# A change to a kernel

A Trainium2 kernel in raw Bass. Each change is traced through the code before it is run; then its result is given, and at the end why.

## The inputs

From the reference program:

~~~python
kernel_name = 'mk_perceiver_d2_seqx_r8_f1fff7'
~~~

The reference program's inputs, by name, type and shape:

~~~text
x: float32 [2, 128, 256]
ctx_2048: float32 [2, 2048, 256]
mask_BxS2_bk0: bool [2, 2048]
L0_attn_A_log: float32 [256, 16]
L0_attn_D: float32 [256]
L0_attn_W_xproj: float32 [288, 256]
L0_ffn_W: float32 [256, 256]
L0_ffn_bias: float32 [256]
L0_ffn_rw1: float32 [64, 256]
L0_ffn_rb1: float32 [64]
L0_ffn_rw2: float32 [32, 64]
L0_ffn_rb2: float32 [32]
L0_ffn_A: float32 [16, 16, 256]
L0_ffn_B: float32 [16, 256, 16]
L0_ffn_gates: float32 [16]
L1_attn_Wq: float32 [256, 2048]
L1_attn_bq: float32 [2048]
L1_attn_Wc: float32 [256, 1]
L1_attn_bc: float32 [1]
L1_attn_Wk: float32 [256, 128]
L1_attn_bk: float32 [128]
L1_attn_Wv: float32 [256, 128]
L1_attn_bv: float32 [128]
L1_attn_Wlk: float32 [256, 2048]
L1_attn_blk: float32 [2048]
L1_attn_Wlv: float32 [256, 2048]
L1_attn_blv: float32 [2048]
L1_attn_qn_w: float32 [128]
L1_attn_kn_w: float32 [128]
L1_attn_sink_k: float32 [16, 128]
L1_attn_sink_v: float32 [16, 128]
L1_attn_Wo: float32 [2048, 256]
L1_attn_bo: float32 [256]
L1_ffn_W1: float32 [8, 256, 512]
L1_ffn_b1: float32 [8, 512]
L1_ffn_W2: float32 [8, 512, 512]
L1_ffn_b2: float32 [8, 512]
L1_ffn_W3: float32 [8, 512, 256]
L1_ffn_b3: float32 [8, 256]
L1_ffn_Wg: float32 [256, 8]
L1_ffn_bg: float32 [8]
~~~

## The kernel

This version passes the check below. Parts that the changes do not touch are left out, as marked.

~~~python
import math
from contextlib import ExitStack
import numpy as np
import concourse.bass as bass
from concourse import mybir
F32 = mybir.dt.float32
F32R = mybir.dt.float32r
BF16 = mybir.dt.bfloat16
U32 = mybir.dt.uint32
U8 = mybir.dt.uint8
ALU = mybir.AluOpType
ACT = mybir.ActivationFunctionType
X_AXIS = mybir.AxisListType.X
P = 128
NB = 2
D = 256
KD = D // P
KEYS = 2048
NCH = KEYS // P
H0, HD0 = 16, 16
HPG = 4
NHG = H0 // HPG
NG = NB * NHG
HALF_K = KEYS // 2
REP = 12
PARTS = 6
QROWS = PARTS * HD0
SROWS = QROWS + 2
VW = 32
MASKED0 = -10000.0
HIDE = -1.0e30
NS = 16
MAX_AT = [0, 0, 1, 2, 3, 4, 4, 5, 6, 7, 8, 8, 9, 10, 11, 12]
SPREAD_AT = [(5, c) for c in range(8, 15)] + [(6, c) for c in (0, 1, *range(4, 11))]
NE0, RANK, HID0 = 16, 16, 64
NH, HD, BLK, NC = 16, 128, 16, 8
SW = P + NC + 1
ROPE = 64
HALF = ROPE // 2
PROJECTIONS = ([(0, j, n) for j in range(2) for n in range(4)] + [(0, 2, 0), (0, 2, 1)]
               + [(1, j, n) for j in range(2) for n in range(4)] + [(0, 2, 2), (0, 2, 3)] + [(1, 2, n) for n in range(4)])
NE, FF = 8, 512
MF = FF // P
W1, W2, W3 = KD * FF, MF * FF, MF * D
RAW = 4
def view(region, start, words, dtype=F32):
    part = region[:, start:start + words]
    return part if dtype == F32 else part.bitcast(dtype)
def perceiver_program(nc, io, out):
    ctx = ExitStack()
    sems = {}
    with ctx:
        def sb(name, shape, dt=F32):
            return ctx.enter_context(nc.sbuf_tensor(name, shape, dt))
        def S(name):
            if name not in sems:
                sems[name] = ctx.enter_context(nc.semaphore(name))
            return sems[name]
        with nc.sbuf_tensor("reg_a", [P, 16384], F32) as reg_a, nc.sbuf_tensor("reg_b", [P, 26112], F32) as reg_b:
            pass
        part_a = sb("part_a", [P, 16384], F32R)
        part_b = sb("part_b", [P, 26112], F32R)
        ctxT = reg_a[:, 0:8192].rearrange("p (b h k) -> p b h k", b=NB, h=KD)
        ctxN = reg_a[:, 8192:16384].rearrange("p (b c d) -> p b c d", b=NB, c=NCH)
        kS = [view(reg_b, 4096 * i, 4096, BF16).rearrange("p (j k) -> p j k", j=HPG) for i in range(3)]
        ctxK = reg_a[:, 0:8192].rearrange("p (b j k) -> p b j k", b=NB, j=HPG)
        part_at = [((reg_b, 12288), (reg_b, 14336), (reg_b, 16384)), ((reg_a, 0), (reg_a, 2048), (reg_b, 18432))]
        ks3 = [[view(r, a, 2048, BF16).rearrange("p (j k) -> p j k", j=HPG) for r, a in ats] for ats in part_at]
        va = [reg_b[:, 20480 + 2048 * i:20480 + 2048 * (i + 1)].rearrange("p (c j w) -> p c j w", c=NCH, j=HPG)
              for i in range(2)]
        pT = [reg_b[:, 24576 + 512 * i:24576 + 512 * (i + 1)] for i in range(3)]
        bc_row = [reg_b[:, a:a + 4096].rearrange("p (n l) -> p n l", n=2 * NS) for a in (12288, 0)]
# ... lines 73 to 77 left out
        p3 = [reg_b[:, 16384 + 2048 * b:16384 + 2048 * (b + 1)] for b in range(NB)]
        p3T = [reg_b[:, 20480 + 2048 * b:20480 + 2048 * (b + 1)].rearrange("p (c q) -> p c q", c=NCH)
               for b in range(NB)]
        roped = reg_b[:, 16384:18432].rearrange("p (h d) -> p h d", h=NH)
# ... lines 82 to 91 left out
        def weights_of(region, at, gap):
            one = region[:, at:at + W1].rearrange("p (k n) -> p k n", k=KD)
            two = region[:, at + gap * W1:at + gap * W1 + W2].rearrange("p (k n) -> p k n", k=MF)
            three = region[:, at + gap * (W1 + W2):at + gap * (W1 + W2) + W3].rearrange("p (k n) -> p k n", k=MF)
            return one, two, three
# ... lines 97 to 144 left out
        rec = [sb(f"rec{b}", [P, H0]) for b in range(NB)]
        o_sb = sb("o_sb", [P, P])
        wx = sb("wx", [P, KD, D + 3 * 2 * NS])
        a_log = sb("a_log", [P, KD, NS])
# ... lines 149 to 202 left out
        ps = ctx.enter_context(nc.psum_tensor("ps", [P, 8, 512], F32))
        score_a = [ps[:, 0:2, :], ps[:, 2:4, :]]
        score_b = [ps[:, 4, :], ps[:, 5, :]]
        def bank(b, i, cols=512):
            return ps[:, 4 * b + i, 0:cols]
        side = ps[:, 6, 256:512]
        def bankb(i):
            return ps[:, i, :].bitcast(BF16)
        block = ctx.enter_context(nc.Block())
        @block.sync
        def _(sp):
            def load(dst, src, name):
                sp.dma_start(dst, src).then_inc(S(name), 16)
# ... lines 216 to 221 left out
            for i in range(3):
                load(kS[i][QROWS:SROWS, :, :], io["ones"].rearrange("r (j k) -> r j k", j=HPG), "ones_in")
            for g in range(NG):
                b, hg = divmod(g, NHG)
                if g >= 3:
                    sp.wait_ge(S("pv_done"), NCH * (g - 2))
                for part, at in enumerate(((0, 3, 5), (1, 4), (2,))):
                    sp.wait_ge(S(f"k{part + 1}_done"), 2 * (b + 1))
                    for t in at:
                        for half in range(2):
                            row = 32 * hg + HD0 * half
                            sp.dma_start(kS[g % 3][HD0 * t:HD0 * (t + 1), :, HALF_K * half:HALF_K * (half + 1)],
                                         ks3[b][part][row:row + HD0, :, :]).then_inc(S(f"kS_in{g % 3}"), 16)
                if g == 0:
                    load(ctxN[:, 0, :, :], io["ctx"][0].rearrange("(c p) d -> p c d", p=P), "ctxN_in0")
# ... lines 237 to 311 left out
        def _(pool):
            def inv_sqrt(t, b):
                pool.wait_ge(S(f"ln_var{b}"), t + 1)
                pool.tensor_tensor(rstd[b][:, :], var_eps[b][:, :], neg_half, ALU.pow).then_inc(S(f"ln_rstd{b}"), 1)
# ... lines 316 to 324 left out
            def state_input(b, h):
                pool.wait_ge(S("dtx_done"), b + 1)
                pool.wait_ge(S("bc_sb"), (8, 20)[b])
                pool.tensor_tensor(state[b][:, h], tmp[b][:, h * P:(h + 1) * P].unsqueeze(1).to_broadcast([P, NS, P]),
                                   bc_row[b][:, 0:NS, :], ALU.mult).then_inc(S("dbx_done"), 1)
            def decay_exponent(h):
                pool.wait_ge(S("ea_done"), 1)
                pool.wait_ge(S("kS_in1"), 16 * REP * 3)
                pool.wait_ge(S("dtx_done"), 1)
                pool.tensor_tensor(decay[0][:, h], dt[0][:, P * h:P * (h + 1)].unsqueeze(1).to_broadcast([P, NS, P]),
                                   ea[:, h, :].unsqueeze(2).to_broadcast([P, NS, P]), ALU.mult)\
                    .then_inc(S("dta_done"), 1)
            for g in range(NG):
                b, hg = divmod(g, NHG)
                if hg == 0:
                    pool.wait_ge(S(f"ctxN_in{b}"), 16)
# ... lines 341 to 359 left out
            def rotated_inv_rms(b, j):
                pool.wait_ge(S("ms_done"), 2 * b + j + 1)
                pool.tensor_tensor(rms[b][:, 16 + 32 * j:32 + 32 * j], rms[b][:, 32 * j:16 + 32 * j],
                                   neg_half.to_broadcast([P, NH]), ALU.pow).then_inc(S("qkrstd_done"), 1)
            def compressed_inv_rms(b):
                pool.wait_ge(S("cms_done"), b + 1)
                pool.tensor_tensor(comp[b][0:NC, 40:41], comp[b][0:NC, 39:40], neg_half[0:NC, :], ALU.pow)\
                    .then_inc(S("crstd_done"), 1)
            def compressed_values(b):
                pool.wait_ge(S("x_done1"), 4)
                pool.wait_ge(S("qkrstd_done"), (2, 4)[b])
                pool.tensor_copy(cvs[32 * b:32 * b + NC, :, :],
                                 ckv[b][:, HD:2 * HD].unsqueeze(1).to_broadcast([NC, NH, HD])).then_inc(S("cvs_done"), 1)
# ... lines 373 to 383 left out
            def round_weights(e, i, name):
                pool.tensor_copy(high[e % 2][i], raw[e % RAW][i]).then_inc(S(name), 1)
# ... lines 386 to 402 left out
        def _(sc):
            steps = [0]
            def link(ins):
                steps[0] += 1
                ins.then_inc(S("act_step"), 1)
                sc.wait_ge(S("act_step"), steps[0])
            def transposed_x(t, b):
                sc.wait_ge(S(f"xT_ps{b}"), t)
                src = side if (t, b) == (1, 0) else bank(b, 0, D)
                sc.copy(xT[b], src.rearrange("p (k q) -> p k q", k=KD)).then_inc(S(f"xT_sb{b}"), 1)
            def key_part1(n):
                b, pair = divmod(n, 2)
                if b == 1:
                    sc.wait_ge(S("k3_done"), 2)
                sc.wait_ge(S(f"ctxK_in{n}"), 16)
                sc.copy(ks3[b][0][:, 2 * pair:2 * pair + 2, :], ctxK[:, b, 2 * pair:2 * pair + 2, :])\
                    .then_inc(S("k1_done"), 1)
            def key_part2(n):
                b, pair = divmod(n, 2)
                sc.wait_ge(S("kres_done"), n + 1)
                sc.copy(ks3[b][1][:, 2 * pair:2 * pair + 2, :], ctxK[:, b, 2 * pair:2 * pair + 2, :])\
                    .then_inc(S("k2_done"), 1)
            key_part1(0)
# ... lines 426 to 428 left out
            for b in range(NB):
                sc.wait_ge(S("qT_ps"), b + 1)
                for i in range(2):
                    sc.copy(qT[b][0:QROWS, 8 * i:8 * i + 8, :],
                            bankb(2 * b + i)[0:QROWS, :].rearrange("p (h q) -> p h q", h=8))\
                        .then_inc(S("qT_sb"), 1)
            def max_rows(g):
                b, hg = divmod(g, NHG)
                sc.wait_ge(S("nmT_ready"), g + 1)
                sc.copy(qT[b][QROWS:SROWS, HPG * hg:HPG * (hg + 1), :],
                        bankb(6)[0:2, 0:HPG * P].rearrange("p (j q) -> p j q", j=HPG)).then_inc(S("nm_rows"), 1)
            key_part1(2)
            key_part1(3)
            def weigh_masked(b):
                sc.wait_ge(S("e_arg"), b + 1)
                sc.activation(e_val[b][:, :], e_arg[b][:, :], ACT.Exp).then_inc(S("e_val"), 1)
            def copy_z(b):
                sc.wait_ge(S("z_ready"), b + 1)
                sc.copy(dt[b][:, :], (side, bank(1, 1, D))[b]).then_inc(S("z_sb"), 1)
            def softplus_exp(b):
                sc.wait_ge(S("z_abs"), b + 1)
                link(sc.activation(tmp[b][:, :], tmp[b][:, :], ACT.Exp, scale=-1.0))
            def softplus_log(b):
                sc.activation(tmp[b][:, :], tmp[b][:, :], ACT.Ln, bias=1.0).then_inc(S("log_done"), 1)
            def bc_copy(b, i):
                sc.wait_ge(S("bc_ps"), 16 * b + i + 1)
                rows = (2, 4)[b]
                src = side if b == 0 else bank(1, 2 + i % 2)
                sc.copy(bc_row[b][:, rows * i:rows * (i + 1), :], src.rearrange("p (n l) -> p n l", n=rows))\
                    .then_inc(S("bc_sb"), 1)
            def decay_exp(b, h):
                sc.wait_ge(S("dta_done"), KD * b + h + 1)
                sc.activation(decay[b][:, h], decay[b][:, h], ACT.Exp, scale=-1.0).then_inc(S("decay_done"), 1)
            def hidden_exp(b):
                sc.wait_ge(S("hid_lin"), b + 1)
                sc.activation(tmp2[b][0:HID0, 0:P], tmp[b][0:HID0, 0:P], ACT.Exp, scale=-1.0)\
                    .then_inc(S("hid_exp"), 1)
            def gap_exp(b):
                sc.wait_ge(S("gap_done"), b + 1)
                sc.activation(small[b][:, 1:2], small[b][:, 0:1], ACT.Exp).then_inc(S("gap_exp"), 1)
            def wxaT(b):
                sc.wait_ge(S("wxaT_ps"), b + 1)
                sc.copy(tmp2[b][:, :], bank(b, 0, D)).then_inc(S("wxaT_sb"), 1)
            def exp3(b):
                sc.wait_ge(S("m3_done"), b + 1)
                sc.activation(p3[b].rearrange("p (i k) -> p i k", i=4), ps[:, 4 * b:4 * b + 4, :], ACT.Exp,
                              bias=m3[b][:, 1:2], scale=1.0 / 16.0, accum_out=m3[b][:, 2:3])\
                    .then_inc(S("p3_done"), 1)
            def p3_columns(b, i):
                sc.wait_ge(S("p3T_ps"), 4 * b + i + 1)
                sc.copy(p3T[b][:, 4 * i:4 * i + 4, :],
                        bank(b, i).rearrange("p (c q) -> p c q", c=4)).then_inc(S("p3T_sb"), 1)
            def state_rates():
                sc.wait_ge(S("ssm_in"), 32)
                sc.activation(ea[:, :, :], a_log[:, :, :], ACT.Exp).then_inc(S("ea_done"), 1)
            beside = {(3, 9): [(state_rates,)], (4, 1): [(weigh_masked, 0)], (4, 10): [(transposed_x, 1, 0)],
                      (4, 12): [(copy_z, 0)], (5, 0): [(softplus_exp, 0)], (5, 1): [(softplus_log, 0)], (6, 2): [(decay_exp, 0, 0)],
                      (6, 6): [(decay_exp, 0, 1)],
                      (7, 11): [(transposed_x, 2, 0)], (7, 13): [(hidden_exp, 0)]}
            for i, (g, c) in enumerate(SPREAD_AT):
                beside.setdefault((g, c + 1), []).append((bc_copy, 0, i))
            max_rows(0)
            for g in range(NG):
                for c in range(NCH):
                    n = NCH * g + c
                    if (g, c) in beside:
                        for step in beside[g, c]:
                            step[0](*step[1:])
                    if g >= 1 and c == 3:
                        sc.wait_ge(S("oT_ready"), g)
                        pb, pg = divmod(g - 1, NHG)
                        sc.copy(o_all[pb][:, pg], ps[:, 6, 0:2 * P].rearrange("p (u j w) -> p u j w", u=2, j=HPG))\
                            .then_inc(S("o_all"), 1)
                    sc.wait_ge(S("score_b"), n + 1)
                    if n >= 3:
                        sc.wait_ge(S("pv_done"), n - 2)
                    sc.activation(pT[n % 3], score_b[n % 2], ACT.Exp).then_inc(S("exp_done"), 1)
                if g + 1 < NG:
                    max_rows(g + 1)
                sc.wait_ge(S("pv_done"), NCH * (g + 1))
                sc.copy(o_sb[:, :], ps[:, 7, 0:P]).then_inc(S("o_sb"), 1)
            sc.wait_ge(S("oT_ready"), NG)
            sc.copy(o_all[1][:, NHG - 1], ps[:, 6, 0:2 * P].rearrange("p (u j w) -> p u j w", u=2, j=HPG))\
                .then_inc(S("o_all"), 1)
            def projected(b, j, quarters=range(4)):
                for n in quarters:
                    sc.wait_ge(S("proj_ps"), PROJECTIONS.index((b, j, n)) + 1)
                    sc.copy((qf, kf, lv)[j][b][:, 4 * n:4 * n + 4, 0:HD],
                            bank(b, n % 2).rearrange("p (h d) -> p h d", h=4)).then_inc(S("proj_sb"), 1)
            def square(b, j):
                sc.wait_ge(S("proj_sb"), PROJECTIONS.index((b, j, 3)) + 1)
                if j == 1:
                    sc.wait_ge(S("q_roped"), b + 1)
                elif b > 0:
                    sc.wait_ge(S("k_roped"), b)
                sc.activation(squares, (qf, kf)[j][b][:, :, 0:HD], ACT.Square).then_inc(S("sq_done"), 1)
            def rotated_columns(b, j):
                for i in range(4):
                    sc.wait_ge(S("qkT_ps"), 8 * b + 4 * j + i + 1)
                    sc.copy((qf, kf)[j][b][:, 4 * i:4 * i + 4, 0:HD],
                            bank(b, 2 + i % 2).rearrange("p (h d) -> p h d", h=4)).then_inc(S("qkT_sb"), 1)
            def block_exp(b):
                sc.wait_ge(S("c_shift"), b + 1)
                sc.activation(ckr[b][0:1, :], ckr[b][0:1, :], ACT.Exp).then_inc(S("c_exp"), 1)
            def block_columns(b):
                sc.wait_ge(S("entT_ps"), b + 1)
                sc.copy(comp[b][:, 0:2 * NC], bank(b, 2, 2 * NC)).then_inc(S("entT_sb"), 1)
            def key_tail(b):
                sc.wait_ge(S("ckT_ps"), b + 1)
                sc.copy(comp[b][:, 16:16 + NC], bank(b, 3, NC)).then_inc(S("ckT_sb"), 1)
                sc.wait_ge(S("ckT_sb"), b + 1)
                sc.copy(kf[b][:, :, HD:HD + NC], comp[b][:, 16:16 + NC].unsqueeze(1).to_broadcast([P, NH, NC]))\
                    .then_inc(S("kT_tail"), 1)
                sc.copy(kf[b][:, :, HD + NC:SW], sinkT.unsqueeze(2)).then_inc(S("kT_tail"), 1)
            def weights(n):
                g, b = divmod(n, NB)
                sc.wait_ge(S("nb_done"), n + 1)
                for j in range(HPG):
                    s = ps[:, 4 * b + j // 2, 256 * (j % 2):256 * (j % 2) + SW]
                    scale = rms[b][:, 16 + HPG * g + j:17 + HPG * g + j]
                    sc.activation(pr[b][:, j, 0:P], s[:, 0:P], ACT.Exp, bias=att[b][:, 8 + j:9 + j],
                                  scale=scale, accum_out=att[b][:, 16 + j:17 + j]).then_inc(S("pr_exp"), 1)
                    sc.activation(pr[b][:, j, P:SW], s[:, P:SW], ACT.Exp, bias=att[b][:, 12 + j:13 + j],
                                  scale=scale, accum_out=att[b][:, 20 + j:21 + j]).then_inc(S("pr_exp"), 1)
# ... lines 553 to 606 left out
            def weight_columns(n):
                b = n % NB
                sc.wait_ge(S("prT_ps"), n + 1)
                sc.copy(prT[b], bank(b, 2).rearrange("p (j q) -> p j q", j=HPG)).then_inc(S("prT_sb"), 1)
                sc.copy(pcT[b][32 * b:32 * b + NC + 1, :, :],
                        bank(b, 3)[0:NC + 1, :].rearrange("p (j q) -> p j q", j=HPG)).then_inc(S("prT_sb"), 1)
            for n in range(NB * NHG):
# ... lines 614 to 622 left out
            def hidden(e, layer):
                for m in range(MF):
                    n = MF * e + m + 1
                    sc.wait_ge(S(f"h{layer + 1}_ps"), n)
                    sc.activation(hid[layer][:, m, :], ps[:, 2 + m, 0:NB * P], ACT.Gelu,
                                  bias=(b1, b2)[layer][:, e, m:m + 1]).then_inc(S(f"h{layer + 1}_sb"), 1)
                    sc.wait_ge(S(f"h{layer + 1}_sb"), n)
                    sc.copy(hid_high[layer][:, m, :], hid[layer][:, m, :]).then_inc(S(f"h{layer + 1}_high"), 1)
            for e in range(NE):
                hidden(e, 0)
                if e + 1 < NE:
                    if e >= 1:
                        sc.wait_ge(S("h2_ps"), MF * e)
                    sc.wait_ge(S(f"expert_in{(e + 1) % RAW}"), 48 * ((e + 1) // RAW + 1))
                    sc.copy(high[(e + 1) % 2][1], raw[(e + 1) % RAW][1]).then_inc(S("w2_high"), 1)
                hidden(e, 1)
                if e == 0:
                    sc.wait_ge(S("combT_ps"), 1)
                    sc.copy(combT, ps[0:NE, 0, 0:NB * P]).then_inc(S("combT_sb"), 1)
        @block.tensor
        def _(pe):
            def x_to_columns(t, b):
                pe.wait_ge(S(f"xn_done{b}"), t + 1)
                dst = side if (t, b) == (1, 0) else bank(b, 0, D)
                for k in range(KD):
                    mm = pe.transpose(dst[:, k * P:(k + 1) * P], xn[b][:, k * P:(k + 1) * P], ident)
                mm.then_inc(S(f"xT_ps{b}"), 1)
            pe.wait_ge(S("const_in"), 32)
            for b in range(NB):
# ... lines 652 to 655 left out
                mm.then_inc(S("qT_ps"), 1)
            def scores_for_max(g, part):
                b, hg = divmod(g, NHG)
                j, quarter = divmod(part, 4)
                m = 8 * g + part // 2
                i = part % 2
                if part == 0:
                    pe.wait_ge(S(f"kS_in{g % 3}"), 16 * REP * (g // 3 + 1))
                    pe.wait_ge(S("qT_sb"), 4)
                if m >= 2 and i == 0:
                    pe.wait_ge(S("max_done"), m - 1)
                q = qT[b][0:QROWS, HPG * hg + j, :]
                k = kS[g % 3][0:QROWS, j, 512 * quarter:512 * (quarter + 1)]
                if quarter < 3:
                    mm = pe.matmul(score_a[m % 2][:, i, :], q, k, start=True, stop=True)
                else:
                    pe.matmul(score_a[m % 2][:, i, 0:384], q, k[:, 0:384], start=True, stop=True)
                    pe.matmul(score_a[m % 2][:, i, 384:512], q, k[:, 384:512], start=True, stop=False)
                    mm = pe.matmul(score_a[m % 2][:, i, 384:512], identb, hide_q, start=False, stop=True)
                if i == 1:
                    mm.then_inc(S("score_a"), 1)
            def max_to_rows(g):
                b, hg = divmod(g, NHG)
                pe.wait_ge(S("nm_done"), g + 1)
                if g >= 2:
                    pe.wait_ge(S("o_all"), g - 1)
                for j in range(HPG):
                    mm = pe.transpose(bankb(6)[0:2, P * j:P * (j + 1)], nm[b][:, HPG * hg + j, :], identb)
                mm.then_inc(S("nmT_ready"), 1)
            def scores_shifted(g, c):
                b, hg = divmod(g, NHG)
                n = NCH * g + c
                if c == 0:
                    pe.wait_ge(S("nm_rows"), g + 1)
                    pe.wait_ge(S("ones_in"), 48)
                if n >= 2:
                    pe.wait_ge(S("exp_done"), n - 1)
                last = c == NCH - 1
                for j in range(HPG):
                    cols = score_b[n % 2][:, P * j:P * (j + 1)]
                    if last:
                        pe.matmul(cols, identb, hide_k, start=True, stop=False)
                    mm = pe.matmul(cols, kS[g % 3][0:SROWS, j, P * c:P * (c + 1)], qT[b][0:SROWS, HPG * hg + j, :],
                                   start=not last, stop=True)
                mm.then_inc(S("score_b"), 1)
            def values(g, c):
                n = NCH * g + c
                if c == 0:
                    pe.wait_ge(S("va_ready"), g + 1)
                    pe.wait_ge(S("ones_set"), 3)
                    if g >= 1:
                        pe.wait_ge(S("o_sb"), g)
                pe.wait_ge(S("exp_done"), n + 1)
                for j in range(HPG):
                    mm = pe.matmul(ps[VW * j:VW * (j + 1), 7, 0:P], va[g % 2][:, c, j, :], pT[n % 3][:, P * j:P * (j + 1)],
                                   start=c == 0, stop=c == NCH - 1)
                mm.then_inc(S("pv_done"), 1)
            def outputs_to_rows(g):
                pe.wait_ge(S("o_sb"), g + 1)
                if g + 1 < NG:
                    pe.wait_ge(S("nm_rows"), g + 2)
                pe.transpose(ps[:, 6, 0:P], o_sb[:, :], ident)
                pe.matmul(ps[:, 6, P:2 * P], later, va[g % 2][:, NCH - 1].rearrange("p j w -> p (j w)"),
                          start=True, stop=True).then_inc(S("oT_ready"), 1)
            def step_sizes(b):
                pe.wait_ge(S("ssm_in"), 32)
                pe.wait_ge(S(f"xT_sb{b}"), 1)
                z = (side, bank(1, 1, D))[b]
                for h in range(KD):
                    for k in range(KD):
                        mm = pe.matmul(z[:, P * h:P * (h + 1)], wx[:, k, P * h:P * (h + 1)], xT[b][:, k, :],
                                       start=k == 0, stop=k == KD - 1)
                mm.then_inc(S("z_ready"), 1)
            def state_maps(b):
                pe.wait_ge(S("z_sb"), b + 1)
                bc = (side[0:96, 0:P], ps[0:96, 5, 256:256 + P])[b]
                for k in range(KD):
                    mm = pe.matmul(bc, wx[:, k, D:D + 3 * 2 * NS], xT[b][:, k, :],
                                   start=k == 0, stop=k == KD - 1)
                mm.then_inc(S("bc_rows"), 1)
            def spread(b, i):
                pe.wait_ge(S("bc_split"), b + 1)
                if b == 0 and i >= 1:
                    pe.wait_ge(S("bc_sb"), i)
                if b == 1 and i >= 2:
                    pe.wait_ge(S("bc_sb"), 16 + i - 1)
                rows = (2, 4)[b]
                dst = side if b == 0 else bank(1, 2 + i % 2)
                for r in range(rows):
                    n = rows * i + r
# ... lines 746 to 748 left out
            def sum_states(b, h):
                pe.wait_ge(S("hc_done"), KD * b + h + 1)
                for n in range(NS):
                    mm = pe.matmul(bank(b, 0)[:, P * h:P * (h + 1)], state[b][:, h, n, :], ident, start=n == 0, stop=n == NS - 1)
                if h == KD - 1:
                    mm.then_inc(S("y_ps"), 1)
            def lora_products(b):
                pe.wait_ge(S("lora_in"), 128)
                pe.wait_ge(S(f"xT_sb{b}"), 2)
                for k in range(KD):
                    mm = pe.matmul(bank(b, 1)[0:HID0, 0:P], rw1[:, k, :], xT[b][:, k, :], start=k == 0, stop=k == KD - 1)
                mm.then_inc(S("hid_ps"), 1)
                for k in range(KD):
                    mm = pe.matmul(bank(b, 2, D), xT[b][:, k, :], w_lora[:, k, D:2 * D], start=k == 0, stop=k == KD - 1)
                mm.then_inc(S("xa_ps"), 1)
            def lora_logits(b):
                pe.wait_ge(S("hid_sb"), b + 1)
                pe.matmul(bank(b, 3)[:, 0:NE0], tmp[b][0:HID0, P:2 * P], rw2[:, :], start=True, stop=True)\
                    .then_inc(S("logit_ps"), 1)
                for k in range(KD):
                    pe.matmul(bank(b, 1, D), xT[b][:, k, :], w_lora[:, k, 0:D], start=k == 0, stop=False)
            def lora_columns(b):
                pe.wait_ge(S("wxa_done"), b + 1)
                for k in range(KD):
                    mm = pe.transpose(bank(b, 0)[:, k * P:(k + 1) * P], tmp[b][:, k * P:(k + 1) * P], ident)
                mm.then_inc(S("wxaT_ps"), 1)
            def lora_up(b):
                pe.wait_ge(S("wxaT_sb"), b + 1)
                for k in range(KD):
                    mm = pe.matmul(bank(b, 1, D), tmp2[b][:, k * P:(k + 1) * P], w_up[:, k, :], start=False,
                                   stop=k == KD - 1)
                mm.then_inc(S("lora_ps"), 1)
            def scores3(b, part):
                if part == 0:
                    pe.wait_ge(S("mask_row"), 2)
                    pe.wait_ge(S(f"xT_sb{b}"), 3)
                    pe.wait_ge(S(f"x_done{b}"), 3)
                    pe.wait_ge(S(f"ctxT_in{b}"), 16)
                for i in range(2 * part, 2 * part + 2):
                    for k in range(KD):
                        pe.matmul(bank(b, i), xT[b][:, k, :], ctxT[:, b, k, 512 * i:512 * (i + 1)],
                                  start=k == 0, stop=False)
                    mm = pe.matmul(bank(b, i), onesb[0:1, :], mask_row[0:1, KEYS * b + 512 * i:KEYS * b + 512 * (i + 1)],
                                   start=False, stop=True)
                if part == 1:
                    mm.then_inc(S("s3_ps"), 1)
            def p3_to_columns(b):
                pe.wait_ge(S("p3_done"), b + 1)
                for i in range(4):
                    for c in range(4):
                        mm = pe.transpose(bank(b, i)[:, P * c:P * (c + 1)],
                                          p3[b][:, P * (4 * i + c):P * (4 * i + c + 1)], ident)
                    mm.then_inc(S("p3T_ps"), 1)
            def outputs3(b):
                for c in range(NCH):
                    if c % 4 == 0:
                        pe.wait_ge(S("p3T_sb"), 4 * b + c // 4 + 1)
                    mm = pe.matmul(bank(b, 0, D), p3T[b][:, c, :], ctxN[:, b, c, :], start=c == 0, stop=c == NCH - 1)
                mm.then_inc(S("o3_ps"), 1)
            def misc_read(name, count):
                pe.wait_ge(S(name), count)
            beside = {(4, 9): [(misc_read, "o_all", 4), (x_to_columns, 1, 0)], (4, 11): [(step_sizes, 0)],
                      (5, 4): [(misc_read, "o_all", 5), (state_maps, 0)], (6, 4): [(misc_read, "o_all", 6)],
                      (7, 0): [(sum_states, 0, 0)], (7, 4): [(sum_states, 0, 1)], (7, 9): [(x_to_columns, 2, 0)],
                      (7, 11): [(lora_products, 0)], (7, 15): [(lora_logits, 0)]}
            for i, at in enumerate(SPREAD_AT):
                beside.setdefault(at, []).append((spread, 0, i))
            read_before_rows = {5: ("z_sb", 1), 6: ("bc_sb", 7), 7: ("bc_sb", 16)}
            read_before_outputs = {5: ("bc_sb", 9)}
            for part in range(16):
                scores_for_max(0, part)
            max_to_rows(0)
            for g in range(NG):
                for c in range(NCH):
                    scores_shifted(g, c)
                    if c == NCH - 1 and g + 1 < NG:
                        if g + 1 in read_before_rows:
                            misc_read(*read_before_rows[g + 1])
                        max_to_rows(g + 1)
                    if c > 0:
                        values(g, c - 1)
                    if c == 2 and g >= 1:
                        if g - 1 in read_before_outputs:
                            misc_read(*read_before_outputs[g - 1])
                        outputs_to_rows(g - 1)
                    if g + 1 < NG:
                        for part in range(16):
                            if MAX_AT[part] == c:
                                scores_for_max(g + 1, part)
                    if (g, c) in beside:
                        for step in beside[g, c]:
                            step[0](*step[1:])
                values(g, NCH - 1)
            outputs_to_rows(NG - 1)
            def projection(b, j, quarters=range(4)):
                pe.wait_ge(S(f"xT_sb{b}"), 4)
                pe.wait_ge(S(f"wqkv_in{j}"), 64)
                for n in quarters:
                    at = PROJECTIONS.index((b, j, n))
                    before = [i for i in range(at) if PROJECTIONS[i][0] == b and PROJECTIONS[i][2] % 2 == n % 2]
                    if before:
                        pe.wait_ge(S("proj_sb"), before[-1] + 1)
                    pe.matmul(bank(b, n % 2), onesb[32 * j:32 * j + 3, :], bias3[32 * j:32 * j + 3, 512 * n:512 * (n + 1)],
                              start=True, stop=False)
                    for i in range(KD):
                        mm = pe.matmul(bank(b, n % 2), xT[b][:, i, :], w_qkv[:, j, i, 512 * n:512 * (n + 1)],
                                       start=False, stop=i == KD - 1)
                    mm.then_inc(S("proj_ps"), 1)
            def rotated_to_columns(b, j):
                pe.wait_ge(S(("q_roped", "k_roped")[j]), b + 1)
                for i in range(4):
                    if i >= 2 or j == 1:
                        pe.wait_ge(S("qkT_sb"), 8 * b + 4 * j + i - 1)
                    for c in range(4):
                        mm = pe.transpose(bank(b, 2 + i % 2)[:, P * c:P * (c + 1)], roped[:, 4 * i + c, :], ident)
                    mm.then_inc(S("qkT_ps"), 1)
            def block_scores(b):
                pe.wait_ge(S("tab_in"), 224)
                pe.wait_ge(S(f"xT_sb{b}"), 4)
                for k in range(KD):
                    mm = pe.matmul(bank(b, 2)[0:1, 0:P], w_c[:, k:k + 1], xT[b][:, k, :], start=k == 0, stop=k == KD - 1)
                mm.then_inc(S("c_ps"), 1)
            def block_column(b):
                pe.wait_ge(S("c_soft"), b + 1)
                pe.matmul(bank(b, 3)[:, 0:1], ckr[b][0:1, :], ident[0:1, 0:1], start=True, stop=True)\
                    .then_inc(S("ccol_ps"), 1)
            def block_entries(b):
                pe.wait_ge(S("in_blk"), b + 1)
                for k in range(KD):
                    mm = pe.matmul(bank(b, 2)[:, NC * k:NC * (k + 1)], xn[b][:, P * k:P * (k + 1)],
                                   comp[b][:, 24:24 + NC], start=True, stop=True)
                mm.then_inc(S("entT_ps"), 1)
            def compressed(b):
                pe.wait_ge(S("entT_sb"), b + 1)
                for k in range(KD):
                    mm = pe.matmul(bank(b, 3)[0:NC, 0:2 * HD], comp[b][:, NC * k:NC * (k + 1)], wkv[:, k, :],
                                   start=k == 0, stop=k == KD - 1)
                mm.then_inc(S("ckv_ps"), 1)
            def compressed_key_columns(b):
                pe.wait_ge(S("ck_roped"), b + 1)
                pe.wait_ge(S("qkT_sb"), (8, 12)[b])
                pe.transpose(bank(b, 3)[:, 0:NC], ckr[b][:, :], ident[0:NC, 0:NC]).then_inc(S("ckT_ps"), 1)
            def scores4(n):
                g, b = divmod(n, NB)
                if g >= 1:
                    pe.wait_ge(S("pr_exp"), 8 * (n - NB + 1))
                for j in range(HPG):
                    h = HPG * g + j
                    s = ps[:, 4 * b + j // 2, 256 * (j % 2):256 * (j % 2) + SW]
                    pe.matmul(s, qf[b][:, h, :], kf[b][:, h, :], start=True, stop=False)
                    mm = pe.matmul(s, identb, hide_s, start=False, stop=True)
                mm.then_inc(S("s4_ps"), 1)
# ... lines 901 to 961 left out
            def weights_to_columns(n):
                g, b = divmod(n, NB)
                pe.wait_ge(S("pr_norm"), 2 * (n + 1))
                if g >= 1:
                    pe.wait_ge(S("mT_sb"), n - NB + 1)
                for j in range(HPG):
                    pe.transpose(bank(b, 2)[:, P * j:P * (j + 1)], pr[b][:, j, 0:P], ident)
                for j in range(HPG):
                    mm = pe.transpose(bank(b, 3)[0:NC + 1, P * j:P * (j + 1)], pr[b][:, j, P:SW], ident)
                mm.then_inc(S("prT_ps"), 1)
            def mix_values(n):
                g, b = divmod(n, NB)
                pe.wait_ge(S("prT_sb"), 2 * (n + 1))
                for j in range(HPG):
                    h = HPG * g + j
                    pe.matmul(bank(b, 3)[:, P * j:P * (j + 1)], lv[b][:, h, :], prT[b][:, j, :], start=True, stop=False)
                    mm = pe.matmul(bank(b, 3)[:, P * j:P * (j + 1)], cvs[32 * b:32 * b + NC + 1, h, :],
                                   pcT[b][32 * b:32 * b + NC + 1, j, :], start=False, stop=True)
                mm.then_inc(S("mT_ps"), 1)
            def attention_out(b, heads):
                for h in heads:
                    if h == 0:
                        pe.wait_ge(S("wo_in"), 16)
                        pe.wait_ge(S("pr_exp"), 8 * (NB * (NHG - 1) + b + 1))
                    if h % HPG == 0:
                        pe.wait_ge(S("mT_sb"), NB * (h // HPG) + b + 1)
                    mm = pe.matmul(bank(b, 0, D), qf[b][:, h, :], w_o[:, h, :], start=h == 0, stop=h == NH - 1)
                if h == NH - 1:
                    mm.then_inc(S("o4_ps"), 1)
            for n in range(NB * NHG):
                if n + 2 < NB * NHG:
                    scores4(n + 2)
                else:
                    attention_out(n % NB, range(0, NH - 2 * HPG))
                weights_to_columns(n)
# ... lines 997 to 1011 left out
            def products(out, terms, lower_done=None, done=0):
                terms = list(terms)
                for i, (left, right) in enumerate(terms):
                    if lower_done:
                        pe.wait_ge(S(lower_done), done + i + 1)
                    for u, v in ((0, 0), (1, 0), (0, 1)):
                        mm = pe.matmul(out, left[u], right[v], start=(i, u, v) == (0, 0, 0),
                                       stop=(i, u, v) == (len(terms) - 1, 0, 1))
                return mm
            def hidden1(e):
                w = high[e % 2][0], low[e % 2][0]
                pe.wait_ge(S("w_low"), 3 * e + 1)
                for m in range(MF):
                    if e >= 1:
                        pe.wait_ge(S("h2_sb"), MF * (e - 1) + m + 1)
                    elif m == MF - 1:
                        pe.wait_ge(S("g_shift"), NB)
                    products(ps[:, 2 + m, 0:NB * P],
                             (([part[:, k, P * m:P * (m + 1)] for part in w], (x_high[:, k, :], x_low[:, k, :]))
                              for k in range(KD))).then_inc(S("h1_ps"), 1)
            def hidden2(e):
                w = high[e % 2][1], low[e % 2][1]
                h = hid_high[0], hid_low[0]
                pe.wait_ge(S("w_low"), 3 * e + 2)
                for m in range(MF):
                    pe.wait_ge(S("h1_sb"), MF * e + m + 1)
                    products(ps[:, 2 + m, 0:NB * P],
                             (([part[:, k, P * m:P * (m + 1)] for part in w], [part[:, k, :] for part in h])
                              for k in range(MF)), "h1_low", MF * e).then_inc(S("h2_ps"), 1)
            def expert_out(e):
                w = high[e % 2][2], low[e % 2][2]
                h = hid_high[1], hid_low[1]
                pe.wait_ge(S("w_low"), 3 * e + 3)
                for b in range(NB):
                    if e >= 1:
                        pe.wait_ge(S("eo_added"), NB * (e - 1) + b + 1)
                    products(ps[:, 6 + b, 0:D],
                             (([part[:, k, P * b:P * (b + 1)] for part in h], [part[:, k, :] for part in w])
                              for k in range(MF)), "h2_low", MF * e).then_inc(S("eo_ps"), 1)
# ... lines 1051 to 1069 left out
        def _(ve):
            steps = [0]
            def link(ins):
                steps[0] += 1
                ins.then_inc(S("dve_step"), 1)
                ve.wait_ge(S("dve_step"), steps[0])
            def ln_stats(t, b):
                if t > 0:
                    ve.wait_ge(S(f"x_done{b}"), t)
                link(ve.bn_stats(stats[b][:, :], x[b][:, :]))
                link(ve.bn_aggr(mean_var[b][:, :], stats[b][:, :]))
                ve.tensor_scalar(var_eps[b][:, :], mean_var[b][:, 1:2], 1e-5, None, ALU.add)\
                    .then_inc(S(f"ln_var{b}"), 1)
            def ln_apply(t, b):
                ve.wait_ge(S(f"ln_rstd{b}"), t + 1)
                ve.tensor_scalar(xn[b][:, :], x[b][:, :], mean_var[b][:, 0:1], rstd[b][:, :],
                                 ALU.subtract, ALU.mult).then_inc(S(f"xn_done{b}"), 1)
            def layer_norm(t):
                for b in range(NB):
                    ln_stats(t, b)
                for b in range(NB):
                    ln_apply(t, b)
            ve.wait_ge(S("x_in"), 32)
            layer_norm(0)
            def key_residue(n):
                b, pair = divmod(n, 2)
                ve.wait_ge(S("k1_done"), n + 1)
                keys = ctxK[:, b, 2 * pair:2 * pair + 2, :]
                ve.tensor_tensor(keys, keys, ks3[b][0][:, 2 * pair:2 * pair + 2, :], ALU.subtract)\
                    .then_inc(S("kres_done"), 1)
            def key_part3(n):
                b, pair = divmod(n, 2)
                ve.wait_ge(S("k2_done"), n + 1)
                ve.wait_ge(S("kres_done"), n + 1)
                ve.tensor_tensor(ks3[b][2][:, 2 * pair:2 * pair + 2, :], ctxK[:, b, 2 * pair:2 * pair + 2, :],
                                 ks3[b][1][:, 2 * pair:2 * pair + 2, :], ALU.subtract).then_inc(S("k3_done"), 1)
            def key_part2(n):
                b, pair = divmod(n, 2)
                ve.wait_ge(S("kres_done"), n + 1)
                ve.tensor_copy(ks3[b][1][:, 2 * pair:2 * pair + 2, :], ctxK[:, b, 2 * pair:2 * pair + 2, :])\
                    .then_inc(S("k2_done"), 1)
            def split_queries(b):
                ve.wait_ge(S(f"xn_done{b}"), 1)
                q = tmp[b][:, :].rearrange("p (h d) -> p h d", h=H0)
                r = tmp2[b][:, :].rearrange("p (h d) -> p h d", h=H0)
                link(ve.tensor_scalar(tmp[b][:, :], xn[b][:, :], 1.0 / math.sqrt(HD0), None, ALU.mult))
                link(ve.tensor_copy(q_split[b][:, :, 0:3, :], q.unsqueeze(2).to_broadcast([P, H0, 3, HD0])))
                link(ve.tensor_tensor(r, q, q_split[b][:, :, 0, :], ALU.subtract))
                link(ve.tensor_copy(q_split[b][:, :, 3:5, :], r.unsqueeze(2).to_broadcast([P, H0, 2, HD0])))
                ve.tensor_tensor(q_split[b][:, :, 5, :], r, q_split[b][:, :, 3, :], ALU.subtract)\
                    .then_inc(S("q_split"), 1)
            def masked_weight(b):
                link(ve.tensor_tensor(e_arg[b][:, :], nm[b][:, :, 0], nm[b][:, :, 1], ALU.add))
                ve.tensor_scalar(e_arg[b][:, :], e_arg[b][:, :], MASKED0, 80.0, ALU.add, ALU.min)\
                    .then_inc(S("e_arg"), 1)
# ... lines 1125 to 1136 left out
            def step_magnitude(b):
                ve.wait_ge(S("z_sb"), b + 1)
                ve.scalar_tensor_tensor(tmp[b][:, :], dt[b][:, :], -1.0, dt[b][:, :], ALU.mult, ALU.max)\
                    .then_inc(S("z_abs"), 1)
            def step_and_input(b):
                ve.wait_ge(S("log_done"), b + 1)
                link(ve.scalar_tensor_tensor(dt[b][:, :], dt[b][:, :], 0.0, tmp[b][:, :], ALU.max, ALU.add))
                ve.wait_ge(S(f"xT_sb{b}"), 1)
                ve.tensor_tensor(tmp[b][:, :].rearrange("p (k l) -> p k l", k=KD),
                                 dt[b][:, :].rearrange("p (k l) -> p k l", k=KD), xT[b], ALU.mult)\
                    .then_inc(S("dtx_done"), 1)
# ... lines 1148 to 1160 left out
            def decay_exponent(b, h):
                ve.wait_ge(S("ea_done"), 1)
                ve.wait_ge(S("dtx_done"), b + 1)
                ve.tensor_tensor(decay[b][:, h], dt[b][:, P * h:P * (h + 1)].unsqueeze(1).to_broadcast([P, NS, P]),
                                 ea[:, h, :].unsqueeze(2).to_broadcast([P, NS, P]), ALU.mult)\
                    .then_inc(S("dta_done"), 1)
            def scan(b, h):
                ve.wait_ge(S("decay_done"), KD * b + h + 1)
                link(ve.memset(decay[b][:, h, :, 0:1], 0.0))
                ve.wait_ge(S("dbx_done"), KD * b + h + 1)
                link(ve.tensor_tensor_scan(state[b][:, h].rearrange("p n l -> p (n l)"),
                                           decay[b][:, h].rearrange("p n l -> p (n l)"),
                                           state[b][:, h].rearrange("p n l -> p (n l)"), 0.0, ALU.mult, ALU.add))
            def read_states(b, h):
                ve.wait_ge(S("bc_sb"), (16, 24)[b])
                ve.tensor_tensor(state[b][:, h], state[b][:, h], bc_row[b][:, NS:2 * NS, :], ALU.mult)\
                    .then_inc(S("hc_done"), 1)
            def add_states(b):
                ve.wait_ge(S("lora_in"), 128)
                ve.wait_ge(S("dta_done"), KD * (b + 1))
                link(ve.tensor_tensor(tmp2[b][:, :], xn[b][:, :], d_row, ALU.mult))
                link(ve.tensor_tensor(x[b][:, :], x[b][:, :], tmp2[b][:, :], ALU.add))
                ve.wait_ge(S("y_ps"), b + 1)
                ve.tensor_tensor(x[b][:, :], bank(b, 0, D), x[b][:, :], ALU.add)\
                    .then_inc(S(f"x_done{b}"), 1)
# ... lines 1186 to 1196 left out
            def lora_top(b):
                ve.wait_ge(S("logit_ps"), b + 1)
                link(ve.tensor_tensor(logit[b][:, :], bank(b, 3, NE0), rb2[:, :], ALU.add))
                link(ve.tensor_tensor(logit[b][:, :], logit[b][:, :], gates[:, :], ALU.add))
                link(ve.max(top8[b][:, :], logit[b][:, :]))
                ve.tensor_tensor(small[b][:, 0:1], top8[b][:, 1:2], top8[b][:, 0:1], ALU.subtract)\
                    .then_inc(S("gap_done"), 1)
                link(ve.max_index(idx8[b][:, :], top8[b][:, :], logit[b][:, :]))
                link(ve.tensor_copy(idxf[b][:, :], idx8[b][:, :]))
# ... lines 1206 to 1218 left out
            def lora_add(b):
                ve.wait_ge(S("mask_in"), 32)
                link(ve.tensor_tensor(x[b][:, :], x[b][:, :], bias0, ALU.add))
                ve.wait_ge(S("lora_ps"), b + 1)
                ve.tensor_tensor(x[b][:, :], bank(b, 1, D), x[b][:, :], ALU.add).then_inc(S(f"x_done{b}"), 1)
            def key_mask():
                ve.wait_ge(S("mask_in"), 32)
                ve.tensor_scalar(mask_row[0:1, :], mask8.bitcast(U8), 16.0e30, -16.0e30, ALU.mult, ALU.add)\
                    .then_inc(S("mask_row"), 2)
            def max3(b):
                ve.wait_ge(S("s3_ps"), b + 1)
                link(ve.reduce_max(m3[b][:, 0:1], ps[:, 4 * b:4 * b + 4, :].rearrange("p i k -> p (i k)"), X_AXIS))
                ve.tensor_scalar(m3[b][:, 1:2], m3[b][:, 0:1], -1.0 / 16.0, None, ALU.mult).then_inc(S("m3_done"), 1)
            def add3(b):
                ve.wait_ge(S("p3_done"), b + 1)
                link(ve.reciprocal(m3[b][:, 3:4], m3[b][:, 2:3]))
                link(ve.tensor_scalar(m3[b][:, 3:4], m3[b][:, 0:1], -8.0e30, m3[b][:, 3:4], ALU.is_gt, ALU.mult))
                ve.wait_ge(S("o3_ps"), b + 1)
                ve.scalar_tensor_tensor(x[b][:, :], bank(b, 0, D), m3[b][:, 3:4], x[b][:, :], ALU.mult, ALU.add)\
                    .then_inc(S(f"x_done{b}"), 1)
# ... lines 1239 to 1250 left out
            def block_scores(b):
                ve.wait_ge(S("c_ps"), b + 1)
                row = ckr[b][0:1, :]
                row3 = row.rearrange("p (c r) -> p c r", c=NC)
                mxb = comp[b][0:1, 120:128]
                link(ve.tensor_scalar(row, bank(b, 2)[0:1, 0:P], b_c, None, ALU.add))
                link(ve.reduce_max(mxb, row3, X_AXIS))
                ve.tensor_tensor(row3, row3, mxb.unsqueeze(2).to_broadcast([1, NC, BLK]), ALU.subtract)\
                    .then_inc(S("c_shift"), 1)
            def block_softmax(b):
                row3 = ckr[b][0:1, :].rearrange("p (c r) -> p c r", c=NC)
                mxb = comp[b][0:1, 120:128]
                ve.wait_ge(S("c_exp"), b + 1)
                link(ve.reduce_sum(mxb, row3, X_AXIS))
                link(ve.reciprocal(mxb, mxb))
                ve.tensor_tensor(row3, row3, mxb.unsqueeze(2).to_broadcast([1, NC, BLK]), ALU.mult)\
                    .then_inc(S("c_soft"), 1)
            def block_map(b):
                ve.wait_ge(S("ccol_ps"), b + 1)
                ve.tensor_scalar(comp[b][:, 24:24 + NC], in_block, bank(b, 3)[:, 0:1], None, ALU.mult)\
                    .then_inc(S("in_blk"), 1)
# ... lines 1272 to 1317 left out
            def rope_q(b):
                rope(b, 0, qf[b], "q", "q_roped")
                link(ve.tensor_scalar(rms[b][:, 16:32], rms[b][:, 16:32], 1.0 / math.sqrt(HD), None, ALU.mult))
            def rope_k(b, meanwhile):
                rope(b, 1, kf[b][:, :, 0:HD], "k", "k_roped", meanwhile)
# ... lines 1323 to 1428 left out
            def mixed(n):
                g, b = divmod(n, NB)
                ve.wait_ge(S("mT_ps"), n + 1)
                ve.tensor_copy(qf[b][:, HPG * g:HPG * (g + 1), :],
                               bank(b, 3).rearrange("p (j q) -> p j q", j=HPG)).then_inc(S("mT_sb"), 1)
            def lower_weights(e, i):
                ve.wait_ge(S(("w13_high", "w2_high", "w13_high")[i]), (2 * e + 1, e + 1, 2 * e + 2)[i])
                ve.tensor_tensor(low[e % 2][i], raw[e % RAW][i], high[e % 2][i], ALU.subtract).then_inc(S("w_low"), 1)
# ... lines 1437 to 1480 left out
            def lower_hidden(e, layer):
                for m in range(MF):
                    ve.wait_ge(S(f"h{layer + 1}_high"), MF * e + m + 1)
                    ve.tensor_tensor(hid_low[layer][:, m, :], hid[layer][:, m, :], hid_high[layer][:, m, :],
                                     ALU.subtract).then_inc(S(f"h{layer + 1}_low"), 1)
            def add_expert(e):
                for b in range(NB):
                    ve.wait_ge(S("eo_ps"), NB * e + b + 1)
                    if e >= 1:
                        ve.wait_ge(S("eo_added"), NB * (e - 1) + b + 1)
                    ve.scalar_tensor_tensor(x[b][:, :], ps[:, 6 + b, 0:D], comb[b][:, e:e + 1], x[b][:, :],
                                            ALU.mult, ALU.add).then_inc(S("eo_added"), 1)
# ... lines 1493 to 1539 left out
def kernel(**inputs):
# ... lines 1541 to 1543 left out
    T = np.transpose
# ... lines 1545 to 1567 left out
    io = {n[3:]: nc.dram_tensor(n, v.shape, mybir.dt.from_np(v.dtype), kind="ExternalInput").ap()
          for n, v in arrays.items()}
    out = nc.dram_tensor("out", (NB, P, D), F32, kind="ExternalOutput").ap()
# ... lines 1571 to 1573 left out
~~~

## The check

Each version is built for the chip and then run in the instruction-level simulator with its race detector on. The run must end, and the outputs must be finite and agree with the reference within bounds. A version can fail by a data race, a semaphore race, a deadlock, NaN or inf, wrong values, a read of memory that it has not written, or a refusal by the build. The simulator fills memory that was never written with NaN and refuses most reads of bytes that still belong to an earlier tile.

## Change 1, to the kernel above

~~~diff
--- before.py
+++ after.py
@@ -30,7 +30,8 @@
 MASKED0 = -10000.0
 HIDE = -1.0e30
 NS = 16
-MAX_AT = [0, 0, 1, 2, 3, 4, 4, 5, 6, 7, 8, 8, 9, 10, 11, 12]
+MAX_AT = [(-1, 2), (0, 2), (1, 3), (2, 2), (3, 2), (4, 3), (5, 2)]
+FIRST_AT = [(3, 4), (4, 4), (5, 4), (6, 4)]
 SPREAD_AT = [(5, c) for c in range(8, 15)] + [(6, c) for c in (0, 1, *range(4, 11))]
 NE0, RANK, HID0 = 16, 16, 64
 NH, HD, BLK, NC = 16, 128, 16, 8
@@ -487,26 +488,30 @@
                       (7, 11): [(transposed_x, 2, 0)], (7, 13): [(hidden_exp, 0)]}
             for i, (g, c) in enumerate(SPREAD_AT):
                 beside.setdefault((g, c + 1), []).append((bc_copy, 0, i))
+            def unnormalised(g):
+                sc.wait_ge(S("pv_done"), NCH * (g + 1))
+                sc.copy(o_sb[:, :], ps[:, 7, 0:P]).then_inc(S("o_sb"), 1)
             max_rows(0)
             for g in range(NG):
                 for c in range(NCH):
                     n = NCH * g + c
-                    if (g, c) in beside:
-                        for step in beside[g, c]:
-                            step[0](*step[1:])
-                    if g >= 1 and c == 3:
+                    if g >= 1 and c == 2:
+                        unnormalised(g - 1)
+                    if g >= 1 and c == 4:
                         sc.wait_ge(S("oT_ready"), g)
                         pb, pg = divmod(g - 1, NHG)
                         sc.copy(o_all[pb][:, pg], ps[:, 6, 0:2 * P].rearrange("p (u j w) -> p u j w", u=2, j=HPG))\
                             .then_inc(S("o_all"), 1)
+                    if (g, c) in beside:
+                        for step in beside[g, c]:
+                            step[0](*step[1:])
+                    if c == NCH - 1 and g + 1 < NG:
+                        max_rows(g + 1)
                     sc.wait_ge(S("score_b"), n + 1)
                     if n >= 3:
                         sc.wait_ge(S("pv_done"), n - 2)
                     sc.activation(pT[n % 3], score_b[n % 2], ACT.Exp).then_inc(S("exp_done"), 1)
-                if g + 1 < NG:
-                    max_rows(g + 1)
-                sc.wait_ge(S("pv_done"), NCH * (g + 1))
-                sc.copy(o_sb[:, :], ps[:, 7, 0:P]).then_inc(S("o_sb"), 1)
+            unnormalised(NG - 1)
             sc.wait_ge(S("oT_ready"), NG)
             sc.copy(o_all[1][:, NHG - 1], ps[:, 6, 0:2 * P].rearrange("p (u j w) -> p u j w", u=2, j=HPG))\
                 .then_inc(S("o_all"), 1)
@@ -815,30 +820,44 @@
                 beside.setdefault(at, []).append((spread, 0, i))
             read_before_rows = {5: ("z_sb", 1), 6: ("bc_sb", 7), 7: ("bc_sb", 16)}
             read_before_outputs = {5: ("bc_sb", 9)}
+            parts_at = {}
+            for nxt in range(1, NG):
+                part = 0
+                for pair, count in FIRST_AT if nxt == 1 else MAX_AT:
+                    g, k = divmod(8 * (nxt - 1) + pair, 8)
+                    parts_at.setdefault((g, k), []).extend((nxt, part + i) for i in range(count))
+                    part += count
+            def side_work(g, c):
+                for step in beside.get((g, c), ()):
+                    step[0](*step[1:])
             for part in range(16):
                 scores_for_max(0, part)
             max_to_rows(0)
             for g in range(NG):
-                for c in range(NCH):
+                for k in range(NCH // 2):
+                    c = 2 * k
                     scores_shifted(g, c)
-                    if c == NCH - 1 and g + 1 < NG:
+                    side_work(g, c)
+                    scores_shifted(g, c + 1)
+                    if k == NCH // 2 - 1 and g + 1 < NG:
                         if g + 1 in read_before_rows:
                             misc_read(*read_before_rows[g + 1])
                         max_to_rows(g + 1)
-                    if c > 0:
+                    if k > 0:
+                        values(g, c - 2)
                         values(g, c - 1)
-                    if c == 2 and g >= 1:
+                    elif g > 0:
+                        values(g - 1, NCH - 2)
+                        values(g - 1, NCH - 1)
+                    if k == 1 and g >= 1:
                         if g - 1 in read_before_outputs:
                             misc_read(*read_before_outputs[g - 1])
                         outputs_to_rows(g - 1)
-                    if g + 1 < NG:
-                        for part in range(16):
-                            if MAX_AT[part] == c:
-                                scores_for_max(g + 1, part)
-                    if (g, c) in beside:
-                        for step in beside[g, c]:
-                            step[0](*step[1:])
-                values(g, NCH - 1)
+                    for nxt, part in parts_at.get((g, k), ()):
+                        scores_for_max(nxt, part)
+                    side_work(g, c + 1)
+            values(NG - 1, NCH - 2)
+            values(NG - 1, NCH - 1)
             outputs_to_rows(NG - 1)
             def projection(b, j, quarters=range(4)):
                 pe.wait_ge(S(f"xT_sb{b}"), 4)
~~~

### Trace

1. Diff, in order.
- Constants: `MAX_AT` becomes pairs with counts, `FIRST_AT` is new. They steer `scores_for_max` (banks 0 to 3, `kS`, `max_done`).
- ScalarE: `unnormalised` (bank 7 to `o_sb`) moves to c == 2 of the next group. The `o_all` copy (bank 6) moves from c == 3 to c == 4, ahead of `beside`. `max_rows(g+1)` moves ahead of the exp of c == 15. One `unnormalised(NG - 1)` follows the loop.
- TensorE: the chunk loop goes in pairs k. `values` lags by a pair, and values 14 and 15 of a group run in the next group's k = 0. `parts_at` places score parts, and `side_work` runs after each of the two score chunks.

2. Part counts. `MAX_AT` gives 2+2+3+2+2+3+2 = 16; `FIRST_AT` gives 4×4 = 16. For nxt = 1 the pairs are (0,3) to (0,6). For nxt = 2, pair -1 gives divmod(7, 8) = (0,7) and pair 5 gives (1,5). For nxt = 7 they are (5,7) to (6,5). Every group's parts precede its `max_to_rows` at (nxt-1, 7). At (0,7), `max_to_rows(1)` is issued before part 0 of group 2, and all 16 parts of group 1 are out. The part order stays 0 to 15, so the `m` sequence holds.

3. Can `score_a` be overwritten early? Part 0 of nxt has m = 8·nxt and waits `max_done` ≥ 8·nxt-1, so m-2 has been reduced. `max_to_rows` before it already needs all maxima of nxt-1. Closed by `pe.wait_ge(S("max_done"), m - 1)`.

4. Does the earlier part 0 find its keys? For nxt = 3 at (1,7): `kS_in0` ≥ 16·12·2 = 384. SP needs `pv_done` ≥ 16, which comes from values(0,15), now at (1,0). For nxt = 7 at (5,7), SP needs `pv_done` ≥ 80, reached at (5,0). The slot's former readers are covered by that count: `scores_shifted(g-3)` completes before its values, because each values call waits for the exp of those scores.

5. `score_b` and `pT`, first trips. k = 0: scores 0 and 1, no values. Exp 0, 1 run. k = 1: scores 2 waits `exp_done` ≥ 1, scores 3 waits ≥ 2, then values 0, 1. Exp 2 needs no `pv_done`; exp 3 waits `pv_done` ≥ 1, met by values 0. k = 2: scores 5 waits exp 3; nothing circular. Middle: scores 2k+1 needs exp 2k-1, which needs values 2k-4, issued in the preceding iteration. The three `pT` slots suffice.

6. Group boundary, g = 1. At (0,7): scores 14, 15, `max_to_rows(1)`, values 12, 13. ScalarE runs `max_rows(1)`, then exp 15. (1,0): scores 16 waits `nm_rows` ≥ 2, scores 17 waits `exp_done` ≥ 16. Exp 16 waits `pv_done` ≥ 14, met by values 13. Then values 14, 15 raise it to 16; exp 17 waits for 15. ScalarE at c == 2 waits `pv_done` ≥ 16 and raises `o_sb` to 1. PE's values(1,0) waits `o_sb` ≥ 1 after scores 18, 19, which need only exp 16, 17. No cycle, and bank 7 is not restarted while being copied.

7. Is `o_sb` overwritten while the transpose reads it? `unnormalised(g)` at (g+1,2) follows ScalarE's own wait `oT_ready` ≥ g at (g,4), which covers `outputs_to_rows(g-1)`. For the last, `oT_ready` ≥ 7 was met at (7,4). Then `outputs_to_rows(7)` waits `o_sb` ≥ 8. Closed.

8. Bank 6 holds rows, outputs and `side`; the Trainium skill's PSUM page says two engines in one bank and quadrant collide even at other columns. `max_to_rows(g)` waits `o_all` ≥ g-1. `outputs_to_rows(g-1)` waits `nm_rows` ≥ g+1. `x_to_columns(1,0)` at (4,9) reads `o_all` ≥ 4 first. `step_sizes` waits `xT_sb0`, `state_maps` waits `o_all` ≥ 5 and `z_sb`, and rows for group 5 wait `z_sb` ≥ 1.

9. Spreads. Index 6 is at (5,14), before scores 15; its copy is ScalarE's (5,15) `beside`, before `max_rows(6)`. PE waits `bc_sb` ≥ 7 before `max_to_rows(6)`. Could spread 7 at (6,0) hit the row read? `scores_shifted(6,0)` waits `nm_rows` ≥ 7 first. Spread 8 ends (6,0); its copy is at ScalarE (6,2), after `unnormalised(5)`, whose pv count 96 is already issued. `outputs_to_rows(5)` waits `bc_sb` ≥ 9. At (6,4) the list is `o_all` ≥ 6, then spread 9. ScalarE copies `o_all` at (6,4) ahead of `beside` and of exp, needing only exp(6,3), already reachable. Spread 15 at (6,10) is copied at (6,11), before the `bc_sb` ≥ 16 wait.

10. Can the mid-pair `side_work` block? (5,4) waits `o_all` ≥ 5 with scores(5,4) issued; ScalarE passes exp(5,3) because values(5,0) is issued. Seven parts of group 6 precede it, as before. (5,8) waits `bc_split`: now 11 parts are out against 12 formerly. The body of split_maps and the VectorE order are left out, so no fault can be shown there. (7,0) now waits `hc_done` ≥ 1 before values(6,14) and (6,15). The printed chain is `bc_sb` ≥ 16 at ScalarE (6,11), `decay_done` ≥ 1 at (6,2) and `dbx_done`; none needs `pv_done` 112.

11. ScalarE waits early in groups. At (4,1) `e_arg` needs group maxima already counted. At (5,0) `z_abs` needs `z_sb`, made at (4,12). PE meanwhile issues more parts than before, four against two at (5,0). (4,9) comes after 14 parts, and part 12 formerly preceded it too. `o_all` at c == 4 still comes before the (4,9) use. In group 6, part 8 comes after scores 5; ScalarE can still reach `decay_exp(0,1)`, first in its (6,6) list.

12. Banks 0 to 3 in group 7: `sum_states` follows `nm_rows` ≥ 8, hence all maxima read. `max_rows(g+1)` writes rows 96, 97 of other heads of `qT` than those in use. Pool's refill of `va` is left out; its printed consumers still signal `pv_done` and `oT_ready` with unchanged counts. The TensorE tail issues values(7,14) and (7,15), reaching 128 for the final copy.

13. Weighing: apart from Pool's refill of `va`, which is left out, the printed waits order the moved accesses traced above, and the values are the same sums in the same order. The riskiest new access is values(g,0) restarting bank 7 after the delayed copy, closed by `pe.wait_ge(S("o_sb"), g)`. The remaining risk is a cycle through the VectorE order that is left out. The forecast is a pass.

Verdict before the run: it passes the check (chance of passing: 84 in 100).

### Result

The version passed the check. It also gave the right result on a Trainium2 chip.

## Why change 1 passed

A near version deadlocked:

~~~text
DeadlockException: Deadlock detected!
simulate(): machine quiescent with 55 timeline(s) still parked — deadlock:
  core 0 I-113: parked on SemWait { wait: SyncWait { sync_type: semaphore, id: 116, ant_name: Some("pv_done"), wait_mode: sem_ge_imm, wait_value: Some(16), wait_reg: None }, receive_overhead_ns: 0 }
  core 0 I-1728: parked on SemWait { wait: SyncWait { sync_type: semaphore, id: 223, ant_name: Some("nm_done"), wait_mode: sem_ge_imm, wait_value: Some(2), wait_reg: None }, receive_overhead_ns: 29 }
[cut]
~~~

From that version to this one:

~~~diff
--- before.py
+++ after.py
@@ -32,5 +32,5 @@
 NS = 16
 MAX_AT = [(-1, 2), (0, 2), (1, 3), (2, 2), (3, 2), (4, 3), (5, 2)]
-FIRST_AT = [(3, 3), (4, 3), (5, 4), (6, 4), (7, 2)]
+FIRST_AT = [(3, 4), (4, 4), (5, 4), (6, 4)]
 SPREAD_AT = [(5, c) for c in range(8, 15)] + [(6, c) for c in (0, 1, *range(4, 11))]
 NE0, RANK, HID0 = 16, 16, 64
@@ -496,14 +496,14 @@
                 for c in range(NCH):
                     n = NCH * g + c
-                    if (g, c) in beside:
-                        for step in beside[g, c]:
-                            step[0](*step[1:])
                     if g >= 1 and c == 2:
                         unnormalised(g - 1)
-                    if g >= 1 and c == 5:
+                    if g >= 1 and c == 4:
                         sc.wait_ge(S("oT_ready"), g)
                         pb, pg = divmod(g - 1, NHG)
                         sc.copy(o_all[pb][:, pg], ps[:, 6, 0:2 * P].rearrange("p (u j w) -> p u j w", u=2, j=HPG))\
                             .then_inc(S("o_all"), 1)
+                    if (g, c) in beside:
+                        for step in beside[g, c]:
+                            step[0](*step[1:])
                     if c == NCH - 1 and g + 1 < NG:
                         max_rows(g + 1)
~~~

`max_to_rows(g + 1)` is issued at `k == NCH // 2 - 1`, before the `parts_at` loop of that same pair, and it waits `nm_done`. All 16 score parts of the next group must therefore be issued by pair 6. `FIRST_AT = [(3, 4), (4, 4), (5, 4), (6, 4)]` does this for group 1.

The near version's last entry, `(7, 2)`, left parts 14 and 15 behind the row transpose. TensorE waits for maxima whose scores stand later in its own queue. The message's wait for `nm_done` at 2 matches `pe.wait_ge(S("nm_done"), g + 1)` with g = 1. The `pv_done` wait at 16 is likely a victim: values 14 and 15 of group 0 now come after that transpose. The rule follows from the code: an engine's queue cannot pass its own wait.

The second hunk removes another cycle, not run because the first stopped the machine. At (6,5) the near version ran `bc_copy` 9 before the `o_all` copy. That copy needs spread 9, which TensorE issues only after `misc_read` of `o_all` at 6. Now the `o_all` copy stands at c == 4, ahead of `beside`.

The trace in hindsight. The forecast was right. Step 2 decided it, by counting 16 parts and placing them all before `max_to_rows`. Step 9 reached the second place, (6,4). Its words "needing only exp(6,3)" are false: the copy also waits `oT_ready` at 6, whose `outputs_to_rows(5)` needs `o_sb` at 6, `nm_rows` at 7 and `bc_sb` at 9. All three are met by then: `bc_copy` 8 runs at (6,2). Steps 10 and 11 rested partly on the left-out VectorE order and the left-out `split_maps`; the passing run settles the doubt about a cycle there.

To carry over. When work on an in-order queue is regrouped, check that everything a wait depends on is issued before that wait, for the special first-group table as well as the general one, and that a copy another engine waits for stands before any step that needs that engine's later work.
